# Reworked start-up of the feed-forward block: order of the setup loads, weight and bias splitting, warm-up clears and setup semaphores

A Trainium2 kernel in raw Bass, reviewed for correctness before it was run.

## The reference

~~~python
import numpy as np
import jax
import jax.numpy as jnp
def _softmax(x, axis=-1):
    return jax.nn.softmax(x, axis=axis)
def _gelu(x):
    return jax.nn.gelu(x, approximate=True)
def _silu(x):
    return jax.nn.silu(x)
def _sigmoid(x):
    return jax.nn.sigmoid(x)
def _layernorm(x, axis=-1, eps=1e-05):
    m = jnp.mean(x, axis=axis, keepdims=True)
    v = jnp.var(x, axis=axis, keepdims=True)
    return (x - m) / jnp.sqrt(v + eps)
def _scatter_add(tgt, idx, src, axis=0):
    return tgt.at[idx].add(src)
def _segment_sum(src, seg, n):
    return jax.ops.segment_sum(src, seg, n)
kernel_name = 'mk_sandwich_d1_jaxref_r2_2a031b'
def setup_inputs(seed: int=0):
    np.random.seed(seed)
    _w = jnp.asarray
    def _L0_attn_setup():
        import jax, jax.numpy as jnp
        import numpy as np
        NEG = 10000.0
        key = jax.random.key(seed)
        ks = jax.random.split(key, 5)
        B, S, D = (2, 1024, 512)
        std = 1.0 / np.sqrt(D)
        return {'x': jax.random.normal(ks[0], (B, S, D), dtype=jnp.float32), 'Wq': jax.random.normal(ks[1], (D, D), dtype=jnp.float32) * std, 'bq': jnp.zeros((D,), jnp.float32), 'Wk': jax.random.normal(ks[2], (D, D), dtype=jnp.float32) * std, 'bk': jnp.zeros((D,), jnp.float32), 'Wv': jax.random.normal(ks[3], (D, D), dtype=jnp.float32) * std, 'bv': jnp.zeros((D,), jnp.float32), 'Wo': jax.random.normal(ks[4], (D, D), dtype=jnp.float32) * std, 'bo': jnp.zeros((D,), jnp.float32)}
    _L0_attn_in = _L0_attn_setup()
    def _L0_ffn_setup():
        import jax, jax.numpy as jnp
        import numpy as np
        B, L, C1, C2, K, K_IN = (4, 512, 512, 512, 32, 32)
        BN_EPS = 1e-05
        def _gated_bottleneck(x2d, conv_w, conv_b, gamma, beta, lin_w, lin_b):
            n = x2d.shape[0]
            g = conv_w.shape[0]
            xc = jnp.einsum('ngf,gf->ng', x2d.reshape(n, g, 4), conv_w) + conv_b
            mean = jnp.mean(xc, axis=0)
            var = jnp.mean((xc - mean) ** 2, axis=0)
            xn = (xc - mean) * jax.lax.rsqrt(var + BN_EPS) * gamma + beta
            xa = jax.nn.gelu(xn, approximate=False)
            return xa @ lin_w.T + lin_b
        key = jax.random.key(seed)
        ks = jax.random.split(key, 8)
        g = C1 // 4
        w_std = (2.0 / C2) ** 0.5
        lin_std = (1.0 / g) ** 0.5
        return {'x': jax.random.normal(ks[0], (B, L, C1), jnp.float32), 'weight': jax.random.normal(ks[1], (C1, C2), jnp.float32) * w_std, 'bias': jnp.zeros((C2,), jnp.float32), 'so_conv_w': jax.random.normal(ks[2], (g, 4), jnp.float32) * 0.5, 'so_conv_b': jnp.zeros((g,), jnp.float32), 'so_gamma': jnp.ones((g,), jnp.float32), 'so_beta': jnp.zeros((g,), jnp.float32), 'so_lin_w': jax.random.normal(ks[3], (C2, g), jnp.float32) * lin_std, 'so_lin_b': jnp.zeros((C2,), jnp.float32), 'si_conv_w': jax.random.normal(ks[4], (g, 4), jnp.float32) * 0.5, 'si_conv_b': jnp.zeros((g,), jnp.float32), 'si_gamma': jnp.ones((g,), jnp.float32), 'si_beta': jnp.zeros((g,), jnp.float32), 'si_lin_w': jax.random.normal(ks[5], (C1, g), jnp.float32) * lin_std, 'si_lin_b': jnp.zeros((C1,), jnp.float32)}
    _L0_ffn_in = _L0_ffn_setup()
    _d = {'L0_attn_x': _L0_attn_in['x'], 'L0_attn_Wq': _L0_attn_in['Wq'], 'L0_attn_bq': _L0_attn_in['bq'], 'L0_attn_Wk': _L0_attn_in['Wk'], 'L0_attn_bk': _L0_attn_in['bk'], 'L0_attn_Wv': _L0_attn_in['Wv'], 'L0_attn_bv': _L0_attn_in['bv'], 'L0_attn_Wo': _L0_attn_in['Wo'], 'L0_attn_bo': _L0_attn_in['bo'], 'L0_ffn_weight': _L0_ffn_in['weight'], 'L0_ffn_bias': _L0_ffn_in['bias'], 'L0_ffn_so_conv_w': _L0_ffn_in['so_conv_w'], 'L0_ffn_so_conv_b': _L0_ffn_in['so_conv_b'], 'L0_ffn_so_gamma': _L0_ffn_in['so_gamma'], 'L0_ffn_so_beta': _L0_ffn_in['so_beta'], 'L0_ffn_so_lin_w': _L0_ffn_in['so_lin_w'], 'L0_ffn_so_lin_b': _L0_ffn_in['so_lin_b'], 'L0_ffn_si_conv_w': _L0_ffn_in['si_conv_w'], 'L0_ffn_si_conv_b': _L0_ffn_in['si_conv_b'], 'L0_ffn_si_gamma': _L0_ffn_in['si_gamma'], 'L0_ffn_si_beta': _L0_ffn_in['si_beta'], 'L0_ffn_si_lin_w': _L0_ffn_in['si_lin_w'], 'L0_ffn_si_lin_b': _L0_ffn_in['si_lin_b']}
    _x0 = _d['L0_attn_x']
    _d['L0_attn_x'] = jax.random.normal(jax.random.fold_in(jax.random.key(seed), 1), (4, 2048, 512), dtype=_x0.dtype)
    del _x0
    return _d
def reference(L0_attn_x, L0_attn_Wq, L0_attn_bq, L0_attn_Wk, L0_attn_bk, L0_attn_Wv, L0_attn_bv, L0_attn_Wo, L0_attn_bo, L0_ffn_weight, L0_ffn_bias, L0_ffn_so_conv_w, L0_ffn_so_conv_b, L0_ffn_so_gamma, L0_ffn_so_beta, L0_ffn_so_lin_w, L0_ffn_so_lin_b, L0_ffn_si_conv_w, L0_ffn_si_conv_b, L0_ffn_si_gamma, L0_ffn_si_beta, L0_ffn_si_lin_w, L0_ffn_si_lin_b):
    def _L0_attn_ref(x, Wq, bq, Wk, bk, Wv, bv, Wo, bo):
        import jax, jax.numpy as jnp
        import numpy as np
        NEG = 10000.0
        q = jax.nn.relu(x @ Wq + bq)
        k = jax.nn.relu(x @ Wk + bk)
        v = jax.nn.relu(x @ Wv + bv)
        D = q.shape[-1]
        e = jnp.einsum('bqd,bkd->bqk', q, k) / jnp.sqrt(jnp.float32(D))
        S = e.shape[-1]
        causal = (jnp.arange(S)[None, :] > jnp.arange(S)[:, None]).astype(e.dtype)
        e = e - NEG * causal[None, :, :]
        e = jnp.exp(e - jnp.max(e, axis=-1, keepdims=True))
        attn = e / jnp.sum(e, axis=-1, keepdims=True)
        y = jnp.einsum('bqk,bkd->bqd', attn, v)
        return jax.nn.relu(y @ Wo + bo)
    def _L0_ffn_ref(x, weight, bias, so_conv_w, so_conv_b, so_gamma, so_beta, so_lin_w, so_lin_b, si_conv_w, si_conv_b, si_gamma, si_beta, si_lin_w, si_lin_b):
        import jax, jax.numpy as jnp
        import numpy as np
        B, L, C1, C2, K, K_IN = (4, 512, 512, 512, 32, 32)
        BN_EPS = 1e-05
        def _gated_bottleneck(x2d, conv_w, conv_b, gamma, beta, lin_w, lin_b):
            n = x2d.shape[0]
            g = conv_w.shape[0]
            xc = jnp.einsum('ngf,gf->ng', x2d.reshape(n, g, 4), conv_w) + conv_b
            mean = jnp.mean(xc, axis=0)
            var = jnp.mean((xc - mean) ** 2, axis=0)
            xn = (xc - mean) * jax.lax.rsqrt(var + BN_EPS) * gamma + beta
            xa = jax.nn.gelu(xn, approximate=False)
            return xa @ lin_w.T + lin_b
        b, l, c1 = x.shape
        c2 = weight.shape[1]
        x2d = x.reshape(b * l, c1)
        bi = jnp.arange(b)[:, None, None]
        li = jnp.arange(l)[None, :, None]
        score_out = jax.nn.softmax(_gated_bottleneck(x2d, so_conv_w, so_conv_b, so_gamma, so_beta, so_lin_w, so_lin_b).reshape(b, l, c2), axis=-1)
        s_v_out, s_i_out = jax.lax.top_k(score_out, K)
        full = jnp.einsum('blc,co->blo', x, weight)
        out_k = jnp.take_along_axis(full, s_i_out, axis=-1) * s_v_out
        out_branch = jnp.zeros((b, l, c2), x.dtype).at[bi, li, s_i_out].add(out_k)
        score_in = jax.nn.softmax(_gated_bottleneck(x2d, si_conv_w, si_conv_b, si_gamma, si_beta, si_lin_w, si_lin_b).reshape(b, l, c1), axis=-1)
        s_v_in, s_i_in = jax.lax.top_k(score_in, K_IN)
        x_gated = jnp.take_along_axis(x, s_i_in, axis=-1) * s_v_in
        x_sparse = jnp.zeros((b, l, c1), x.dtype).at[bi, li, s_i_in].add(x_gated)
        in_branch = jnp.einsum('blc,co->blo', x_sparse, weight)
        return out_branch + in_branch + bias
    x = L0_attn_x
    x = x + _layernorm(_L0_attn_ref(_layernorm(x, axis=-1), L0_attn_Wq, L0_attn_bq, L0_attn_Wk, L0_attn_bk, L0_attn_Wv, L0_attn_bv, L0_attn_Wo, L0_attn_bo), axis=-1)
    x = x + _layernorm(_L0_ffn_ref(_layernorm(x, axis=-1), L0_ffn_weight, L0_ffn_bias, L0_ffn_so_conv_w, L0_ffn_so_conv_b, L0_ffn_so_gamma, L0_ffn_so_beta, L0_ffn_so_lin_w, L0_ffn_so_lin_b, L0_ffn_si_conv_w, L0_ffn_si_conv_b, L0_ffn_si_gamma, L0_ffn_si_beta, L0_ffn_si_lin_w, L0_ffn_si_lin_b), axis=-1)
    return x
_drawn_inputs = setup_inputs
def setup_inputs(seed=0):
    import zlib
    import numpy as np
    out = dict(_drawn_inputs(seed))
    spreads = {'L0_attn_bq': (0.0, 0.8),
     'L0_attn_bk': (0.0, 0.8),
     'L0_attn_bv': (0.0, 0.1),
     'L0_attn_bo': (0.0, 0.1),
     'L0_ffn_bias': (0.0, 0.1),
     'L0_ffn_so_conv_b': (0.0, 0.8),
     'L0_ffn_so_gamma': (1.0, 0.6),
     'L0_ffn_so_beta': (0.0, 0.8),
     'L0_ffn_so_lin_b': (0.0, 0.8),
     'L0_ffn_si_conv_b': (0.0, 0.8),
     'L0_ffn_si_gamma': (1.0, 0.6),
     'L0_ffn_si_beta': (0.0, 0.8),
     'L0_ffn_si_lin_b': (0.0, 0.8)}
    factors = {'L0_ffn_weight': 3.065,
     'L0_ffn_so_conv_w': 4.731,
     'L0_ffn_so_lin_w': 4.507,
     'L0_ffn_si_conv_w': 4.934,
     'L0_ffn_si_lin_w': 4.665}
    for name, (base, spread) in spreads.items():
        noise = np.random.default_rng([zlib.crc32(name.encode()), seed]).standard_normal(out[name].shape)
        drawn = base * np.exp(spread * noise) if base else spread * noise
        out[name] = jnp.asarray(drawn.astype(out[name].dtype))
    for name, factor in factors.items():
        out[name] = (out[name] * factor).astype(out[name].dtype)
    return out
~~~

## The kernel before

This version passed the check below.

Parts that the change does not touch are left out, as marked.

~~~python
from contextlib import ExitStack
import numpy as np
import concourse.bass as bass
from concourse import mybir
F32 = mybir.dt.float32
F16 = mybir.dt.float16
ALU = mybir.AluOpType
ACT = mybir.ActivationFunctionType
AX = mybir.AxisListType
P = 128
B, S, D = 4, 2048, 512
G = D // 4
C = D // P
TILES = S // P
GROUP = 4
GROUPS = TILES // GROUP
TOPK = 32
EPS = 1e-5
NEG = 10000.0
W_SCALE = 2.0 ** 8
A_SCALE = 2.0 ** 5
P_SCALE = 2.0 ** 13
QKV_DOWN = A_SCALE / (W_SCALE * W_SCALE)
S_SCALE = 1.0 / (A_SCALE * A_SCALE * float(np.sqrt(np.float32(D))))
Y_DOWN = 1.0 / P_SCALE
O_DOWN = 1.0 / (A_SCALE * W_SCALE)
L_DOWN = 1.0 / (A_SCALE * W_SCALE)
FF_SCALE = W_SCALE * W_SCALE
SIDE = 8
def chunks_of(t):
    return t // GROUP + 1
CHUNKS = sum(chunks_of(t) for t in range(TILES))
# ... lines 33 to 41 left out
def layer_block(nc, x, wqkvo, bqk, bv, bo, ffw, ffb, linw, linb, convw, chan, ident, negid, mask, out):
    ctx = ExitStack()
    with ctx:
        def sem(name):
            return ctx.enter_context(nc.semaphore(name))
        def sig(name, per, late=0, step=1):
            return Signal(sem(name), per, late, step)
        x1_d = nc.dram_tensor("x1_scratch", [(B + 1) * TILES + GROUP, P, D], F32, kind="Internal").ap()
        h2_d = nc.dram_tensor("h2_scratch", [(B + 1) * TILES, P, D], F32, kind="Internal").ap()
        xc_d = nc.dram_tensor("xc_scratch", [(B + 1) * TILES, P, 2 * P], F32, kind="Internal").ap()
        x_t = x.rearrange("b (t p) d -> (b t) p d", p=P)
        out_t = out.rearrange("b (t p) d -> (b t) p d", p=P)
        psum = ctx.enter_context(nc.psum_tensor("psum", [P, 8, 512], F32))
        T_BANK = [psum[:, n, :] for n in (0, 1)]
        M_BANK = [psum[:, n, :] for n in (2, 3, 4, 5)]
        Y_BANK = [psum[:, n, :] for n in (6, 7)]
        def keep(name, shape, dt):
            return ctx.enter_context(nc.sbuf_tensor(name, shape, dt))
# ... lines 60 to 63 left out
        with ExitStack() as actx:
            def sa(name, shape, dt):
                return actx.enter_context(nc.sbuf_tensor(name, shape, dt))
# ... lines 67 to 101 left out
            ve2 = sa("ve2", [P, 1], F32)
            rs2 = sa("rs2", [P, 2, 2], F32)
            st3 = sa("st3", [P, 6], F32)
            mv3 = sa("mv3", [P, 2, 2], F32)
            ve3 = sa("ve3", [P, 1], F32)
            rs3 = sa("rs3", [P, 2, 1], F32)
        with ExitStack() as bctx:
            def sc(name, shape, dt):
                return bctx.enter_context(nc.sbuf_tensor(name, shape, dt))
            fw = sc("fw", [P, 2, C, D], F16)
            lw = sc("lw", [P, 2, 2, D], F16)
            lb = sc("lb", [2, 2, D], F16)
            lb_raw = sc("lb_raw", [1, 2, D], F32)
            lb_half = sc("lb_half", [1, 2, 2, D], F16)
            ones = sc("ones", [2, P], F16)
            ffb_b = sc("ffb_b", [P, D], F32)
            nid = sc("nid", [P, P], F16)
            wstage = sc("wstage", [P, C, D], F32)
            lstage = sc("lstage", [P, 2, D], F32)
            bn_mv = sc("bn_mv", [P, 2, 2], F32)
            bn_ve = sc("bn_ve", [P, 2], F32)
            bn_sc = sc("bn_sc", [P, 2], F32)
            bn_bi = sc("bn_bi", [P, 2], F32)
            xcg = sc("xcg", [P, 2, GROUP, 2, P], F32)
            xa = sc("xa", [P, GROUP, 2, P], F32)
            xaT = sc("xaT", [P, 2, 2, GROUP, 2, P], F16)
            h2 = sc("h2", [P, 4, D], F32)
            x1 = sc("x1", [P, 4, D], F32)
# ... lines 130 to 192 left out
        T_ITEMS = len(t_items)
# ... lines 194 to 275 left out
        with nc.Block() as block:
            @block.sync
            def _(sp):
                for s in signals_of["sp"]:
                    s.prime(sp)
                sp.dma_start(idn[:], ident).then_inc(const_in, 16)
                for dst, src in ((bqk_s[:], bqk), (bv_b[:], bv)):
                    sp.dma_start(dst, src).then_inc(bias_in, 16)
                w_stage = v[:].rearrange("p h t n -> p (h t n)").bitcast(F32).rearrange("p (w c n) -> p w c n", w=4, c=C)
                def load_x(b, g):
# ... lines 286 to 321 left out
                for dst, src in ((chan_s[:], chan), (bo_b[:], bo), (cw_b[:], convw), (mask_s[:], mask)):
                    sp.dma_start(dst, src).then_inc(const_in, 16)
                sp.wait_ge(setup_pool, 2)
                sp.dma_start(h2_d[TILES - GROUP], hb[:, 0, :]).then_inc(row_out, 16)
# ... lines 326 to 473 left out
            def _(act):
# ... lines 475 to 477 left out
                def weight_hi(w):
                    act.wait_ge(w_in[w], 16)
                    nc.scalar.activation(w_hi[:, w], w_stage[:, w], ACT.Copy, scale=W_SCALE).then_inc(setup_act, 1)
                def hi_half(b, step, dst, scale):
                    act.wait_ge(t_ps.sem, t_at(t_ps, b, step))
                    src = t_bank(step)[:, 0:dst.shape[-1]] if len(dst.shape) == 2 else t_bank(step).rearrange("p (c n) -> p c n", c=C)
                    nc.scalar.activation(dst, src, ACT.Copy, scale=scale).then_inc(t_hi.sem, 1)
                def hi_h(b, t):
                    j = t % GROUP
                    hi_half(b, ("hT", t), hT[(t // GROUP) % 2][:, 0, :, P * j:P * (j + 1)], W_SCALE)
                def relu_kq(b, g, kind, c):
# ... lines 489 to 496 left out
                    nc.scalar.activation(dst[:, 0, c, 512 * g:512 * (g + 1)], m_bank(step), ACT.Relu, bias=bias,
                                         scale=QKV_DOWN).then_inc(kq_ev.sem, 1)
                def hi_v(b, t):
                    act.wait_ge(v_ev.sem, v_ev.at(b, t))
# ... lines 501 to 504 left out
                def normed(b, t):
                    act.wait_ge(rs2_ok.sem, rs2_ok.at(b, t))
                    nc.scalar.activation(ob[:, t % 2, :], ob[:, t % 2, :], ACT.Identity, bias=rs2[:, t % 2, 1:2],
                                         scale=rs2[:, t % 2, 0:1]).then_inc(n_ok.sem, 1)
                def conv_out(b, t):
                    act.wait_ge(x_ps.sem, x_ps.at(b, t))
# ... lines 511 to 577 left out
            def _(dve):
# ... lines 579 to 581 left out
                def weight_lo(n, w):
                    dve.wait_ge(setup_act, n + 1)
                    nc.vector.scalar_tensor_tensor(w_lo[:, w], w_stage[:, w], W_SCALE, w_hi[:, w], ALU.mult, ALU.subtract) \
                        .then_inc(setup_dve, 1)
                def lo_half(b, step, dst, hi, scale):
                    dve.wait_ge(t_hi.sem, t_at(t_hi, b, step))
                    src = t_bank(step)[:, 0:dst.shape[-1]] if len(dst.shape) == 2 else t_bank(step).rearrange("p (c n) -> p c n", c=C)
                    nc.vector.scalar_tensor_tensor(dst, src, scale, hi, ALU.mult, ALU.subtract).then_inc(t_lo.sem, 1)
                def lo_h(b, t):
                    j, h = t % GROUP, hT[(t // GROUP) % 2]
# ... lines 592 to 597 left out
                def ln_norm(b, g):
                    dve.wait_ge(ln_rs.sem, ln_rs.at(b, g))
                    for j in range(GROUP):
                        nc.vector.tensor_scalar(xg[:, j, :], xg[:, j, :], mv1[:, g % 2, j, 0:1], rs1[:, g % 2, j:j + 1],
                                                ALU.subtract, ALU.mult).then_inc(hn_ok.sem, 1)
                def lo_kq(b, g, kind, c):
                    n = 8 * g + 4 * kind + c
                    dst = (kT, qT)[kind][:, :, c, 512 * g:512 * (g + 1)]
                    dve.wait_ge(kq_ev.sem, kq_ev.at(b, n))
                    nc.vector.tensor_tensor(dst[:, 1], raw[:, n % 2, :], dst[:, 0], ALU.subtract).then_inc(kq_lo.sem, 1)
                def bias_v(b, g, j):
                    t = GROUP * g + j
# ... lines 610 to 635 left out
                def second_norm(b, t):
# ... lines 637 to 639 left out
                    nc.vector.tensor_scalar(hb[:, t % 2, :], xr[:, t % 4, :], mv3[:, t % 2, 0:1], rs3[:, t % 2, 0:1],
                                            ALU.subtract, ALU.mult).then_inc(h2_ok.sem, 1)
                def convolution(b, t, r):
                    dve.wait_ge(h2_ok.sem, h2_ok.at(b, t))
                    dve.wait_ge(xc_ok.sem, xc_ok.at(b, 2 * t + r - 1))
                    nc.vector.tensor_tensor(prod[:], hb[:, t % 2, :], cw_b[:, r, :], ALU.mult).then_inc(pr_ok.sem, 1)
                    dve.wait_ge(pr_ok.sem, pr_ok.at(b, 2 * t + r))
                    dve.wait_ge(x_ps.sem, x_ps.at(b, t - 2))
# ... lines 648 to 767 left out
            def _(pool):
                for s in signals_of["pool"]:
                    s.prime(pool)
                nc.gpsimd.memset(expo[:], -0.5).then_inc(setup_pool, 1)
                def ln_scale(b, g):
                    wait_apart(pool, ln_mv, ln_mv.at(b, GROUP * g + GROUP - 1))
                    nc.gpsimd.tensor_scalar(ve1[:], mv1[:, g % 2, :, 1], EPS, None, ALU.add).then_inc(ln_ve.sem, 1)
                    pool.wait_ge(ln_ve.sem, ln_ve.at(b, g))
                    nc.gpsimd.tensor_tensor(rs1[:, g % 2, :], ve1[:], expo[:, 0:GROUP], ALU.pow).then_inc(ln_rs.sem, 1)
                def attention_scale(b, t):
                    m = mv2[:, t % 2, :]
                    wait_apart(pool, mv2_ok, mv2_ok.at(b, t))
                    nc.gpsimd.tensor_scalar(ve2[:], m[:, 1:2], EPS, None, ALU.add).then_inc(ve2_ok.sem, 1)
                    pool.wait_ge(ve2_ok.sem, ve2_ok.at(b, t))
                    nc.gpsimd.tensor_tensor(rs2[:, t % 2, 0:1], ve2[:], expo[:, 0:1], ALU.pow).then_inc(rsd2_ok.sem, 1)
                    wait_apart(pool, rsd2_ok, rsd2_ok.at(b, t))
                    nc.gpsimd.tensor_scalar(rs2[:, t % 2, 1:2], m[:, 0:1], rs2[:, t % 2, 0:1], -1.0, ALU.mult, ALU.mult) \
                        .then_inc(rs2_ok.sem, 1)
                def residual(b, t):
                    pool.wait_ge(n_ok.sem, n_ok.at(b, t))
                    pool.wait_ge(xr_in[t % 4].sem, xr_in[t % 4].at(b, t // 4))
                    nc.gpsimd.tensor_tensor(xr[:, t % 4, :], ob[:, t % 2, :], xr[:, t % 4, :], ALU.add).then_inc(x1_ok.sem, 1)
                def second_scale(b, t):
                    wait_apart(pool, mv3_ok, mv3_ok.at(b, t))
                    nc.gpsimd.tensor_scalar(ve3[:], mv3[:, t % 2, 1:2], EPS, None, ALU.add).then_inc(ve3_ok.sem, 1)
                    pool.wait_ge(ve3_ok.sem, ve3_ok.at(b, t))
                    nc.gpsimd.tensor_tensor(rs3[:, t % 2, :], ve3[:], expo[:, 0:1], ALU.pow).then_inc(rs3_ok.sem, 1)
                def late_tiles(b, g):
                    if g < 2:
# ... lines 797 to 802 left out
                for a in (yT, ob, xr, hb, xcs, xcT, mv2, mv3, rs2, rs3):
                    nc.gpsimd.memset(a[:], 0.0)
                nc.gpsimd.memset(bn_all[:], 0.0).then_inc(setup_pool, 1)
                pool.wait_ge(setup_pool, 2)
                with pool.Fori(0, B) as b:
# ... lines 808 to 815 left out
                            ln_scale(b + 1, 0)
                        if 0 <= i - 5 < TILES:
                            second_scale(b, i - 5)
                        if 0 <= i - 4 < TILES:
                            residual(b, i - 4)
                for g in range(GROUPS):
                    late_tiles(B, g)
        R = B * TILES // SIDE
        def sig_b(name, per, late=0, step=1):
            return Signal(sem("b_" + name), per, late, step)
        LAG_IN, LAG_Z, LAG_STAT, LAG_NORM, LAG_OUT = 2, 3, 4, 5, 6
        TOP_STEPS = 2 * (2 * (TOPK // 8) - 1)
        setup_b = {e: sem("setup_b_" + e) for e in ("in", "act", "dve", "pool", "lb")}
        xc_in = [sig_b(f"xc_in{n}", 1, step=16) for n in range(2)]
        h2_in = [sig_b(f"h2_in{n}", SIDE // 4, step=16) for n in range(4)]
        x1_in = [sig_b(f"x1_in{n}", SIDE // 4, late=int(n >= 2), step=16) for n in range(4)]
        out_st = [sig_b(f"out_st{n}", SIDE // 2, late=LAG_OUT // 2, step=16) for n in range(2)]
        gelu_ok = sig_b("gelu_ok", 2)
        xa_hi = sig_b("xa_hi", 2)
        xa_lo = sig_b("xa_lo", 2)
        lg_ps = sig_b("lg_ps", 2 * SIDE)
        mx_ok = sig_b("mx_ok", 2 * SIDE)
        nmx_ok = sig_b("nmx_ok", 2 * SIDE)
        e8_ok = sig_b("e8_ok", 2 * SIDE)
        ex_ok = sig_b("ex_ok", 2 * SIDE)
# ... lines 841 to 875 left out
        L_BANK = [psum[:, n, :] for n in (0, 1)]
        HT_BANK, XT_BANK = psum[:, 2, :], psum[:, 3, :]
        F_BANK = [psum[:, n, :] for n in (4, 5)]
        I_BANK = [psum[:, n, :] for n in (6, 7)]
        OUT, IN = 0, 1
        def tile_row(r, n):
            return r * -SIDE + (B * TILES - GROUP - GROUP * (n // GROUP) + n % GROUP)
        with nc.Block() as block:
            @block.sync
            def _(sp):
                for s in signals_b["sp"]:
                    s.prime(sp)
                sp.dma_start(wstage[:], ffw.rearrange("(c p) n -> p c n", p=P)).then_inc(setup_b["in"], 16)
                sp.dma_start(lstage[:], linw).then_inc(setup_b["in"], 16)
                sp.dma_start(lb_raw[:], linb).then_inc(setup_b["in"], 16)
                sp.dma_start(ffb_b[:], ffb).then_inc(setup_b["in"], 16)
                sp.dma_start(nid[:], negid).then_inc(setup_b["in"], 16)
                def load_conv(r, side):
                    if side < 2:
                        sp.wait_ge(gelu_ok.sem, gelu_ok.at(r, side - 2))
                    else:
                        sp.wait_ge(gelu_ok.sem, gelu_ok.at(r, 0))
                    rows = xc_d[bass.ds(tile_row(r, GROUP * side) + TILES, GROUP)].rearrange("t p n -> p t n")
                    sp.dma_start(xcg[:, side % 2].rearrange("p t r n -> p t (r n)"), rows).then_inc(xc_in[side % 2].sem, 16)
                def load_h2(r, n):
                    sp.wait_ge(xs_ok.sem, xs_ok.at(r, n - 4))
                    sp.wait_ge(hT_ps.sem, hT_ps.at(r, n - 4))
                    sp.dma_start(h2[:, n % 4, :], h2_d[bass.ds(tile_row(r, n) + TILES, 1)].rearrange("o p n -> (o p) n")) \
                        .then_inc(h2_in[n % 4].sem, 16)
                def load_x1(r, n):
                    sp.wait_ge(out_ok.sem, out_ok.at(r, n - 4))
                    sp.dma_start(x1[:, n % 4, :], x1_d[bass.ds(tile_row(r, n) + TILES, 1)].rearrange("o p n -> (o p) n")) \
                        .then_inc(x1_in[n % 4].sem, 16)
                def store(r, n):
                    sp.wait_ge(out_ok.sem, out_ok.at(r, n))
                    sp.dma_start(out[bass.ds(tile_row(r, n), 1)].rearrange("o p n -> (o p) n"), zn[:, n % 2, :]) \
                        .then_inc(out_st[n % 2].sem, 16)
                load_conv(0, 0)
                sp.wait_ge(setup_b["pool"], 1)
                sp.wait_ge(setup_b["dve"], 1)
                sp.wait_ge(setup_b["act"], 3)
                sp.wait_ge(setup_b["dve"], 4)
                for a in range(2):
                    sp.dma_start(lb[a:a + 1], lb_half[:, a]).then_inc(setup_b["lb"], 16)
                load_h2(0, 0)
                with sp.Fori(0, R) as r:
                    for n in range(SIDE):
                        if n == 0:
                            load_conv(r, 1)
                        if n == GROUP:
                            load_conv(r, 2)
                        load_h2(r, n + 1)
                        load_x1(r, n - 2)
                        store(r, n - LAG_OUT)
                for n in range(LAG_OUT):
                    if n < 2:
                        load_x1(R, n - 2)
                    store(R, n - LAG_OUT)
                sp.wait_ge(h2_in[0].sem, h2_in[0].at(R, 0))
                for s in out_st:
                    sp.wait_ge(s.sem, s.at(R, -1))
            @block.tensor
            def _(pe):
                for s in signals_b["pe"]:
                    s.prime(pe)
                pe.wait_ge(setup_b["in"], 16 * 5)
                pe.wait_ge(setup_b["dve"], 4)
                pe.wait_ge(setup_b["pool"], 1)
                pe.wait_ge(setup_b["lb"], 32)
                def three(outp, n, total, stat, mov, fresh=True):
                    for k, (a, c) in enumerate(((0, 0), (0, 1), (1, 0))):
                        mm = nc.tensor.matmul(outp, stat(a), mov(c), start=(fresh and n == 0 and k == 0),
                                              stop=(n == total - 1 and k == 2))
                    return mm
                def logits(r, n):
                    group, j = (n // GROUP) % 2, n % GROUP
                    pe.wait_ge(xa_lo.sem, xa_lo.at(r, n // GROUP))
                    for s in range(2):
                        pe.wait_ge(ex_ok.sem, ex_ok.at(r, 2 * n - 2 + s))
                        nc.tensor.matmul(L_BANK[s], ones[:], lb[:, s, :], start=True, stop=False)
                        three(L_BANK[s], 0, 1, lambda a: xaT[:, group, a, j, s, :], lambda a: lw[:, s, a, :],
                              fresh=False).then_inc(lg_ps.sem, 1)
                def transposed(src, bank, signal):
                    for c in range(C):
                        mm = nc.tensor.matmul(bank[:, P * c:P * (c + 1)], src[:, P * c:P * (c + 1)], idn[:],
                                              is_transpose=True, start=(c == 0), stop=(c == C - 1), skip_group_check=True)
                    mm.then_inc(signal.sem, 1)
                def less_hi(bank, hi, signal):
                    nc.tensor.matmul(bank, nid[:], hi.rearrange("p c n -> p (c n)"), start=False, stop=True,
                                     skip_group_check=True).then_inc(signal.sem, 1)
# ... lines 966 to 969 left out
                def step(r, n, tail=False):
# ... lines 971 to 986 left out
                        pe.wait_ge(xs_ok.sem, xs_ok.at(r, m))
                        pe.wait_ge(xT_lo.sem, xT_lo.at(r, m - 1))
                        transposed(xs[:, m % 2, :], XT_BANK, xT_ps)
                    if due(LAG_IN):
                        k = n - LAG_IN
                        pe.wait_ge(xT_lo.sem, xT_lo.at(r, k))
                        pe.wait_ge(tin_ok.sem, tin_ok.at(r, k - 2))
                        product(I_BANK[k % 2], xsT[:, k % 2], in_ps)
                    if due(1):
                        pe.wait_ge(xT_hi.sem, xT_hi.at(r, m))
                        less_hi(XT_BANK, xsT[:, m % 2, 0], xm_ps)
                logits(0, 0)
                with pe.Fori(0, R) as r:
                    for n in range(SIDE):
                        step(r, n)
                for n in range(LAG_OUT):
                    step(R, n, tail=True)
            @block.scalar
            def _(act):
                for s in signals_b["act"]:
                    s.prime(act)
                act.wait_ge(setup_b["in"], 16 * 5)
                nc.scalar.activation(fw[:, 0], wstage[:], ACT.Copy, scale=W_SCALE).then_inc(setup_b["act"], 1)
                nc.scalar.activation(lw[:, :, 0, :], lstage[:], ACT.Copy, scale=W_SCALE).then_inc(setup_b["act"], 1)
                nc.scalar.activation(lb_half[:, 0], lb_raw[:], ACT.Copy, scale=W_SCALE).then_inc(setup_b["act"], 1)
                act.wait_ge(setup_b["pool"], 6)
                act.wait_ge(setup_b["dve"], 4)
                def gelu(r, side):
                    slot = side % 2
                    act.wait_ge(xc_in[slot].sem, xc_in[slot].at(r, side // 2))
                    act.wait_ge(xa_lo.sem, xa_lo.at(r, side - 1))
                    for s in range(2):
                        i = nc.scalar.activation(xa[:, :, s, :], xcg[:, slot, :, s, :], ACT.Gelu, bias=bn_bi[:, s:s + 1],
                                                 scale=bn_sc[:, s:s + 1])
                    i.then_inc(gelu_ok.sem, 1)
                    act.wait_ge(gelu_ok.sem, gelu_ok.at(r, side))
                    act.wait_ge(lg_ps.sem, lg_ps.at(r, 2 * (GROUP * (side - 1)) - 1))
                    nc.scalar.activation(xaT[:, slot, 0].rearrange("p t s n -> p (t s n)"),
                                         xa[:].rearrange("p t s n -> p (t s n)"), ACT.Copy, scale=A_SCALE).then_inc(xa_hi.sem, 1)
                def exponentials(r, n):
                    for s in range(2):
                        i = 2 * n + s
                        act.wait_ge(mx_ok.sem, mx_ok.at(r, i))
                        nc.scalar.activation(nmx[:, s:s + 1], m8[:, s, 0:1], ACT.Copy, scale=-L_DOWN).then_inc(nmx_ok.sem, 1)
                    for s in range(2):
                        i = 2 * n + s
# ... lines 1033 to 1036 left out
                        nc.scalar.activation(ex[:, n % 4, s, :], L_BANK[s], ACT.Exp, bias=nmx[:, s:s + 1], scale=L_DOWN,
                                             accum_out=den[:, n % 2, s:s + 1]).then_inc(ex_ok.sem, 1)
                def half(r, k, before, bank, dst, after):
                    act.wait_ge(before.sem, before.at(r, k))
                    nc.scalar.activation(dst, bank.rearrange("p (c n) -> p c n", c=C), ACT.Copy, scale=W_SCALE) \
                        .then_inc(after.sem, 1)
                def step(r, n, tail=False):
# ... lines 1044 to 1068 left out
                    if due(LAG_STAT):
# ... lines 1070 to 1072 left out
                        act.wait_ge(zsq_ok.sem, zsq_ok.at(r, k - 1))
                        nc.scalar.activation(junk[:], z, ACT.Copy, accum_out=zsum[:, k % 2:k % 2 + 1]).then_inc(zsum_ok.sem, 1)
                        act.wait_ge(zsum_ok.sem, zsum_ok.at(r, k))
                        nc.scalar.activation(zneg[:, k % 4:k % 4 + 1], zsum[:, k % 2:k % 2 + 1], ACT.Copy, scale=-1.0 / D) \
                            .then_inc(zneg_ok.sem, 1)
                        act.wait_ge(zneg_ok.sem, zneg_ok.at(r, k))
                        nc.scalar.activation(junk[:], z, ACT.Square, bias=zneg[:, k % 4:k % 4 + 1],
                                             accum_out=zsq[:, k % 2:k % 2 + 1]).then_inc(zsq_ok.sem, 1)
                    if due(LAG_NORM):
                        k = n - LAG_NORM
                        act.wait_ge(zsc_ok.sem, zsc_ok.at(r, k))
                        act.wait_ge(out_st[k % 2].sem, out_st[k % 2].at(r, k // 2 - 1))
                        nc.scalar.activation(zn[:, k % 2, :], zz[:, k % 8, :], ACT.Identity, bias=zsc[:, k % 2, 1:2],
                                             scale=zsc[:, k % 2, 0:1]).then_inc(zn_ok.sem, 1)
                    if not tail and n == 1:
                        gelu(r, 1)
                    if not tail and n == GROUP + 1:
                        gelu(r, 2)
                gelu(0, 0)
                exponentials(0, 0)
                with act.Fori(0, R) as r:
                    for n in range(SIDE):
                        step(r, n)
                for n in range(LAG_OUT):
                    step(R, n, tail=True)
            @block.vector
            def _(dve):
                for s in signals_b["dve"]:
                    s.prime(dve)
                for a in (ex, rest, h2T, xsT, zn):
                    nc.vector.memset(a[:], 0.0)
                nc.vector.memset(ones[:], A_SCALE)
                for s in range(2):
                    i = nc.vector.bn_aggr(bn_mv[:, s, :], bn_all[:, TILES:, s, :])
                i.then_inc(setup_b["dve"], 1)
                dve.wait_ge(setup_b["in"], 16 * 5)
                nc.vector.tensor_scalar(ffb_b[:], ffb_b[:], FF_SCALE, None, ALU.mult)
                for n, (dst, src, hi) in enumerate(((fw[:, 1], wstage[:], fw[:, 0]), (lw[:, :, 1, :], lstage[:], lw[:, :, 0, :]),
                                                    (lb_half[:, 1], lb_raw[:], lb_half[:, 0]))):
                    dve.wait_ge(setup_b["act"], n + 1)
                    nc.vector.scalar_tensor_tensor(dst, src, W_SCALE, hi, ALU.mult, ALU.subtract).then_inc(setup_b["dve"], 1)
                dve.wait_ge(setup_b["pool"], 1)
                def gelu_lo(r, side):
                    dve.wait_ge(xa_hi.sem, xa_hi.at(r, side))
                    hi, lo = (xaT[:, side % 2, a].rearrange("p t s n -> p (t s n)") for a in range(2))
                    nc.vector.scalar_tensor_tensor(lo, xa[:].rearrange("p t s n -> p (t s n)"), A_SCALE, hi, ALU.mult,
                                                   ALU.subtract).then_inc(xa_lo.sem, 1)
                def largest(r, n):
                    for s in range(2):
                        wait_apart(dve, lg_ps, lg_ps.at(r, 2 * n + s))
                        nc.vector.max(m8[:, s, :], L_BANK[s]).then_inc(mx_ok.sem, 1)
                def step(r, n):
                    first = TOP_STEPS * n
                    def remove(k, s, dst, eight, src):
                        if k == 0:
                            dve.wait_ge(ex_ok.sem, ex_ok.at(r, 2 * n + s))
                        if k == 6:
                            dve.wait_ge(sel_ok.sem, sel_ok.at(r, 2 * (n - 2) + 1))
                        wait_apart(dve, top_ok, top_ok.at(r, first + 2 * k + s - 2))
                        nc.vector.match_replace(dst, eight, src, 0.0).then_inc(top_ok.sem, 1)
                    def next_eight(k, s, dst, src):
                        wait_apart(dve, top_ok, top_ok.at(r, first + 2 * k + s - 2))
                        nc.vector.max(dst, src).then_inc(top_ok.sem, 1)
                    for s in range(2):
                        remove(0, s, cut[:, s, 0, :], e8[:, s, :], ex[:, n % 4, s, :])
# ... lines 1138 to 1141 left out
                    dve.wait_ge(ex_ok.sem, ex_ok.at(r, 2 * n + 1))
                    nc.vector.reciprocal(rden[:, n % 4, :], den[:, n % 2, :]).then_inc(rden_ok.sem, 1)
                    largest(r, n + 1)
                    for s in range(2):
                        next_eight(3, s, c8[:, s, 1, :], cut[:, s, 1, :])
                    for s in range(2):
                        remove(4, s, cut[:, s, 0, :], c8[:, s, 1, :], cut[:, s, 1, :])
                    if n == 2:
                        gelu_lo(r, 1)
                    if n == GROUP + 2:
                        gelu_lo(r, 2)
                    for s in range(2):
                        next_eight(5, s, c8[:, s, 2, :], cut[:, s, 0, :])
                    for s in range(2):
                        remove(6, s, rest[:, n % 2, s, :], c8[:, s, 2, :], cut[:, s, 0, :])
                gelu_lo(0, 0)
                largest(0, 0)
                with dve.Fori(0, R) as r:
                    for n in range(SIDE):
                        step(r, n)
            @block.gpsimd
            def _(pool):
                for s in signals_b["pool"]:
                    s.prime(pool)
                for a in (h2, x1, zz, t_in, rden, zneg, zsc):
                    nc.gpsimd.memset(a[:], 0.0)
                nc.gpsimd.memset(zsq[:], 0.0).then_inc(setup_b["pool"], 1)
                pool.wait_ge(setup_b["dve"], 1)
                for n, op in enumerate((
                        lambda: nc.gpsimd.tensor_scalar(bn_ve[:], bn_mv[:, :, 1], EPS, None, ALU.add),
                        lambda: nc.gpsimd.tensor_tensor(bn_ve[:], bn_ve[:], expo[:, 0:2], ALU.pow),
                        lambda: nc.gpsimd.tensor_tensor(bn_sc[:], bn_ve[:], chan_s[:, :, 1], ALU.mult),
                        lambda: nc.gpsimd.tensor_tensor(bn_bi[:], bn_mv[:, :, 0], bn_sc[:], ALU.mult),
                        lambda: nc.gpsimd.tensor_tensor(bn_bi[:], chan_s[:, :, 2], bn_bi[:], ALU.subtract))):
                    pool.wait_ge(setup_b["pool"], n + 1)
                    op().then_inc(setup_b["pool"], 1)
                pool.wait_ge(setup_b["dve"], 2)
                def step(r, n, tail=False):
                    def due(lag):
                        return not tail or n - lag < 0
                    if due(1):
                        k = n - 1
                        top = TOP_STEPS * (k + 1) - 1
                        slot = k % 2
                        pool.wait_ge(top_ok.sem, top_ok.at(r, top))
                        pool.wait_ge(xs_ok.sem, xs_ok.at(r, k - 2))
                        nc.gpsimd.tensor_tensor(sel[:, slot, IN, :], ex[:, k % 4, IN, :], rest[:, slot, IN, :], ALU.subtract) \
                            .then_inc(sel_ok.sem, 1)
                        pool.wait_ge(sel_ok.sem, sel_ok.at(r, 2 * k))
                        pool.wait_ge(xT_ps.sem, xT_ps.at(r, k - 2))
                        pool.wait_ge(h2_in[k % 4].sem, h2_in[k % 4].at(r, k // 4))
                        nc.gpsimd.tensor_tensor(xs[:, slot, :], sel[:, slot, IN, :], h2[:, k % 4, :], ALU.mult).then_inc(xs_ok.sem, 1)
                        pool.wait_ge(t1_ok.sem, t1_ok.at(r, k - 2))
                        nc.gpsimd.tensor_tensor(sel[:, slot, OUT, :], ex[:, k % 4, OUT, :], rest[:, slot, OUT, :], ALU.subtract) \
                            .then_inc(sel_ok.sem, 1)
                        pool.wait_ge(sel_ok.sem, sel_ok.at(r, 2 * k + 1))
                        pool.wait_ge(tf_ok.sem, tf_ok.at(r, k))
                        nc.gpsimd.tensor_tensor(zz[:, k % 8, :], zz[:, k % 8, :], sel[:, slot, OUT, :], ALU.mult).then_inc(t1_ok.sem, 1)
                    if due(LAG_Z):
                        k = n - LAG_Z
                        z = zz[:, k % 8, :]
                        pool.wait_ge(tin_ok.sem, tin_ok.at(r, k))
                        pool.wait_ge(t1_ok.sem, t1_ok.at(r, k))
                        nc.gpsimd.tensor_tensor(z, z, t_in[:, k % 2, :], ALU.add).then_inc(z0_ok.sem, 1)
                        pool.wait_ge(z0_ok.sem, z0_ok.at(r, k))
                        nc.gpsimd.tensor_tensor(z, z, ffb_b[:], ALU.add).then_inc(z_ok.sem, 1)
                    if due(LAG_NORM):
                        k = n - LAG_NORM
# ... lines 1210 to 1212 left out
                        pool.wait_ge(zvar_ok.sem, zvar_ok.at(r, k))
                        nc.gpsimd.tensor_tensor(zsc[:, k % 2, 0:1], zvar[:], expo[:, 0:1], ALU.pow).then_inc(zrs_ok.sem, 1)
                        pool.wait_ge(zrs_ok.sem, zrs_ok.at(r, k))
                        nc.gpsimd.tensor_tensor(zsc[:, k % 2, 1:2], zneg[:, k % 4:k % 4 + 1], zsc[:, k % 2, 0:1], ALU.mult) \
                            .then_inc(zsc_ok.sem, 1)
                    if due(LAG_OUT):
                        k = n - LAG_OUT
                        pool.wait_ge(zn_ok.sem, zn_ok.at(r, k))
                        pool.wait_ge(x1_in[k % 4].sem, x1_in[k % 4].at(r, k // 4))
                        nc.gpsimd.tensor_tensor(zn[:, k % 2, :], zn[:, k % 2, :], x1[:, k % 4, :], ALU.add).then_inc(out_ok.sem, 1)
                with pool.Fori(0, R) as r:
                    for n in range(SIDE):
# ... lines 1225 to 1227 left out
OUT_ROWS = B * TILES + 8
def kernel(**inputs):
# ... lines 1230 to 1235 left out
    def columns(v):
        return v.reshape(-1, P).T
    ident = np.eye(P, dtype=np.float32)
    negid = (-np.eye(P) / W_SCALE).astype(np.float16)
    mask = np.zeros((P, 512), np.float32)
    mask[:, 384:] = np.where(np.arange(P)[None, :] > np.arange(P)[:, None], -NEG / S_SCALE, 0.0)
    arrays = {
        "x": a("attn_x"),
        "wqkvo": np.stack([a("attn_W" + w) for w in "qkvo"]),
        "bqk": np.ascontiguousarray(np.stack([columns(a("attn_b" + w)) for w in "qk"], 1)),
        "bv": rows(a("attn_bv")), "bo": rows(a("attn_bo")),
        "ffw": a("ffn_weight"), "ffb": rows(a("ffn_bias")),
        "linw": np.ascontiguousarray(np.stack([a("ffn_so_lin_w").T, a("ffn_si_lin_w").T], 1)),
        "linb": np.stack([a("ffn_so_lin_b"), a("ffn_si_lin_b")])[None],
        "convw": np.ascontiguousarray(np.stack([rows(a("ffn_so_conv_w").ravel()), rows(a("ffn_si_conv_w").ravel())], 1)),
        "chan": np.ascontiguousarray(np.stack([np.stack([a(f"ffn_{s}_{n}") for n in ("conv_b", "gamma", "beta")], 1)
                                               for s in ("so", "si")], 1)),
        "ident": ident, "negid": negid, "mask": mask,
    }
    nc = bacc.Bacc("TRN2", target_bir_lowering=False, num_devices=1)
    aps = [nc.dram_tensor(n, v.shape, mybir.dt.from_np(v.dtype), kind="ExternalInput").ap() for n, v in arrays.items()]
    out = nc.dram_tensor("out", [OUT_ROWS, P, D], F32, kind="ExternalOutput").ap()
    layer_block(nc, *aps, out)
    r = run_bass_kernel_spmd(nc, [arrays], core_ids=[0])
    return np.asarray(r.results[0]["out"])[:B * TILES].reshape(B, S, D)
~~~

## The change

The change shortens the start of the second block by letting the first gelu and logits run before the large feed-forward weight has arrived. Loads are split into a small early set (`lin`) and a large late set (`ffw`), and each engine waits only for what its next work needs. The two bias rows are now built in place on two partitions from a duplicated input, using a column of the identity as a per-partition selector, so the SBUF-to-SBUF copies of `lb_half` disappear. The warm-up clears shrink to the slots that negative tile numbers read before anything writes them.

~~~diff
--- before.py
+++ after.py
@@ -110,10 +110,10 @@
                 return bctx.enter_context(nc.sbuf_tensor(name, shape, dt))
             fw = sc("fw", [P, 2, C, D], F16)
             lw = sc("lw", [P, 2, 2, D], F16)
             lb = sc("lb", [2, 2, D], F16)
-            lb_raw = sc("lb_raw", [1, 2, D], F32)
-            lb_half = sc("lb_half", [1, 2, 2, D], F16)
+            lb_raw = sc("lb_raw", [2, 2, D], F32)
+            lb_hi = sc("lb_hi", [2, 2, D], F16)
             ones = sc("ones", [2, P], F16)
             ffb_b = sc("ffb_b", [P, D], F32)
             nid = sc("nid", [P, P], F16)
             wstage = sc("wstage", [P, C, D], F32)
@@ -824,9 +824,9 @@
         def sig_b(name, per, late=0, step=1):
             return Signal(sem("b_" + name), per, late, step)
         LAG_IN, LAG_Z, LAG_STAT, LAG_NORM, LAG_OUT = 2, 3, 4, 5, 6
         TOP_STEPS = 2 * (2 * (TOPK // 8) - 1)
-        setup_b = {e: sem("setup_b_" + e) for e in ("in", "act", "dve", "pool", "lb")}
+        setup_b = {e: sem("setup_b_" + e) for e in ("lin", "ffw", "act", "dve", "pool")}
         xc_in = [sig_b(f"xc_in{n}", 1, step=16) for n in range(2)]
         h2_in = [sig_b(f"h2_in{n}", SIDE // 4, step=16) for n in range(4)]
         x1_in = [sig_b(f"x1_in{n}", SIDE // 4, late=int(n >= 2), step=16) for n in range(4)]
         out_st = [sig_b(f"out_st{n}", SIDE // 2, late=LAG_OUT // 2, step=16) for n in range(2)]
@@ -884,13 +884,8 @@
             @block.sync
             def _(sp):
                 for s in signals_b["sp"]:
                     s.prime(sp)
-                sp.dma_start(wstage[:], ffw.rearrange("(c p) n -> p c n", p=P)).then_inc(setup_b["in"], 16)
-                sp.dma_start(lstage[:], linw).then_inc(setup_b["in"], 16)
-                sp.dma_start(lb_raw[:], linb).then_inc(setup_b["in"], 16)
-                sp.dma_start(ffb_b[:], ffb).then_inc(setup_b["in"], 16)
-                sp.dma_start(nid[:], negid).then_inc(setup_b["in"], 16)
                 def load_conv(r, side):
                     if side < 2:
                         sp.wait_ge(gelu_ok.sem, gelu_ok.at(r, side - 2))
                     else:
@@ -910,15 +905,14 @@
                     sp.wait_ge(out_ok.sem, out_ok.at(r, n))
                     sp.dma_start(out[bass.ds(tile_row(r, n), 1)].rearrange("o p n -> (o p) n"), zn[:, n % 2, :]) \
                         .then_inc(out_st[n % 2].sem, 16)
                 load_conv(0, 0)
-                sp.wait_ge(setup_b["pool"], 1)
-                sp.wait_ge(setup_b["dve"], 1)
-                sp.wait_ge(setup_b["act"], 3)
-                sp.wait_ge(setup_b["dve"], 4)
-                for a in range(2):
-                    sp.dma_start(lb[a:a + 1], lb_half[:, a]).then_inc(setup_b["lb"], 16)
+                for dst, src in ((lstage[:], linw), (lb_raw[:], linb), (nid[:], negid)):
+                    sp.dma_start(dst, src).then_inc(setup_b["lin"], 16)
+                sp.dma_start(wstage[:], ffw.rearrange("(c p) n -> p c n", p=P)).then_inc(setup_b["ffw"], 16)
+                sp.dma_start(ffb_b[:], ffb).then_inc(setup_b["ffw"], 16)
                 load_h2(0, 0)
+                sp.wait_ge(setup_b["pool"], 6)
                 with sp.Fori(0, R) as r:
                     for n in range(SIDE):
                         if n == 0:
                             load_conv(r, 1)
@@ -937,12 +931,10 @@
             @block.tensor
             def _(pe):
                 for s in signals_b["pe"]:
                     s.prime(pe)
-                pe.wait_ge(setup_b["in"], 16 * 5)
-                pe.wait_ge(setup_b["dve"], 4)
-                pe.wait_ge(setup_b["pool"], 1)
-                pe.wait_ge(setup_b["lb"], 32)
+                pe.wait_ge(setup_b["lin"], 16 * 3)
+                pe.wait_ge(setup_b["dve"], 3)
                 def three(outp, n, total, stat, mov, fresh=True):
                     for k, (a, c) in enumerate(((0, 0), (0, 1), (1, 0))):
                         mm = nc.tensor.matmul(outp, stat(a), mov(c), start=(fresh and n == 0 and k == 0),
                                               stop=(n == total - 1 and k == 2))
@@ -995,8 +987,10 @@
                     if due(1):
                         pe.wait_ge(xT_hi.sem, xT_hi.at(r, m))
                         less_hi(XT_BANK, xsT[:, m % 2, 0], xm_ps)
                 logits(0, 0)
+                pe.wait_ge(setup_b["dve"], 5)
+                pe.wait_ge(setup_b["pool"], 6)
                 with pe.Fori(0, R) as r:
                     for n in range(SIDE):
                         step(r, n)
                 for n in range(LAG_OUT):
@@ -1004,14 +998,8 @@
             @block.scalar
             def _(act):
                 for s in signals_b["act"]:
                     s.prime(act)
-                act.wait_ge(setup_b["in"], 16 * 5)
-                nc.scalar.activation(fw[:, 0], wstage[:], ACT.Copy, scale=W_SCALE).then_inc(setup_b["act"], 1)
-                nc.scalar.activation(lw[:, :, 0, :], lstage[:], ACT.Copy, scale=W_SCALE).then_inc(setup_b["act"], 1)
-                nc.scalar.activation(lb_half[:, 0], lb_raw[:], ACT.Copy, scale=W_SCALE).then_inc(setup_b["act"], 1)
-                act.wait_ge(setup_b["pool"], 6)
-                act.wait_ge(setup_b["dve"], 4)
                 def gelu(r, side):
                     slot = side % 2
                     act.wait_ge(xc_in[slot].sem, xc_in[slot].at(r, side // 2))
                     act.wait_ge(xa_lo.sem, xa_lo.at(r, side - 1))
@@ -1087,10 +1075,20 @@
                     if not tail and n == 1:
                         gelu(r, 1)
                     if not tail and n == GROUP + 1:
                         gelu(r, 2)
+                act.wait_ge(setup_b["lin"], 16 * 3)
+                nc.scalar.activation(lw[:, :, 0, :], lstage[:], ACT.Copy, scale=W_SCALE).then_inc(setup_b["act"], 1)
+                nc.scalar.activation(lb_raw[:], lb_raw[:], ACT.Copy, scale=W_SCALE).then_inc(setup_b["act"], 1)
+                act.wait_ge(setup_b["act"], 2)
+                nc.scalar.activation(lb_hi[:], lb_raw[:], ACT.Copy).then_inc(setup_b["act"], 1)
+                act.wait_ge(setup_b["pool"], 5)
                 gelu(0, 0)
+                act.wait_ge(setup_b["ffw"], 16 * 2)
+                nc.scalar.activation(fw[:, 0], wstage[:], ACT.Copy, scale=W_SCALE).then_inc(setup_b["act"], 1)
                 exponentials(0, 0)
+                act.wait_ge(setup_b["pool"], 6)
+                act.wait_ge(setup_b["dve"], 5)
                 with act.Fori(0, R) as r:
                     for n in range(SIDE):
                         step(r, n)
                 for n in range(LAG_OUT):
@@ -1098,21 +1096,20 @@
             @block.vector
             def _(dve):
                 for s in signals_b["dve"]:
                     s.prime(dve)
-                for a in (ex, rest, h2T, xsT, zn):
-                    nc.vector.memset(a[:], 0.0)
-                nc.vector.memset(ones[:], A_SCALE)
                 for s in range(2):
                     i = nc.vector.bn_aggr(bn_mv[:, s, :], bn_all[:, TILES:, s, :])
                 i.then_inc(setup_b["dve"], 1)
-                dve.wait_ge(setup_b["in"], 16 * 5)
-                nc.vector.tensor_scalar(ffb_b[:], ffb_b[:], FF_SCALE, None, ALU.mult)
-                for n, (dst, src, hi) in enumerate(((fw[:, 1], wstage[:], fw[:, 0]), (lw[:, :, 1, :], lstage[:], lw[:, :, 0, :]),
-                                                    (lb_half[:, 1], lb_raw[:], lb_half[:, 0]))):
-                    dve.wait_ge(setup_b["act"], n + 1)
-                    nc.vector.scalar_tensor_tensor(dst, src, W_SCALE, hi, ALU.mult, ALU.subtract).then_inc(setup_b["dve"], 1)
-                dve.wait_ge(setup_b["pool"], 1)
+                for a in (ex[:, 3], rest[:, 1], h2T[:, 1], xsT[:, 0], zn[:, 0]):
+                    nc.vector.memset(a, 0.0)
+                nc.vector.memset(ones[:], -A_SCALE)
+                dve.wait_ge(setup_b["act"], 1)
+                nc.vector.scalar_tensor_tensor(lw[:, :, 1, :], lstage[:], W_SCALE, lw[:, :, 0, :], ALU.mult, ALU.subtract) \
+                    .then_inc(setup_b["dve"], 1)
+                dve.wait_ge(setup_b["act"], 3)
+                nc.vector.scalar_tensor_tensor(lb[:], lb_hi[:], idn[0:2, 1:2], lb_raw[:], ALU.mult, ALU.subtract) \
+                    .then_inc(setup_b["dve"], 1)
                 def gelu_lo(r, side):
                     dve.wait_ge(xa_hi.sem, xa_hi.at(r, side))
                     hi, lo = (xaT[:, side % 2, a].rearrange("p t s n -> p (t s n)") for a in range(2))
                     nc.vector.scalar_tensor_tensor(lo, xa[:].rearrange("p t s n -> p (t s n)"), A_SCALE, hi, ALU.mult,
@@ -1154,29 +1151,36 @@
                         next_eight(5, s, c8[:, s, 2, :], cut[:, s, 0, :])
                     for s in range(2):
                         remove(6, s, rest[:, n % 2, s, :], c8[:, s, 2, :], cut[:, s, 0, :])
                 gelu_lo(0, 0)
+                dve.wait_ge(setup_b["ffw"], 16 * 2)
+                nc.vector.tensor_scalar(ffb_b[:], ffb_b[:], FF_SCALE, None, ALU.mult).then_inc(setup_b["dve"], 1)
                 largest(0, 0)
+                dve.wait_ge(setup_b["act"], 4)
+                nc.vector.scalar_tensor_tensor(fw[:, 1], wstage[:], W_SCALE, fw[:, 0], ALU.mult, ALU.subtract) \
+                    .then_inc(setup_b["dve"], 1)
+                dve.wait_ge(setup_b["pool"], 6)
                 with dve.Fori(0, R) as r:
                     for n in range(SIDE):
                         step(r, n)
             @block.gpsimd
             def _(pool):
                 for s in signals_b["pool"]:
                     s.prime(pool)
-                for a in (h2, x1, zz, t_in, rden, zneg, zsc):
-                    nc.gpsimd.memset(a[:], 0.0)
-                nc.gpsimd.memset(zsq[:], 0.0).then_inc(setup_b["pool"], 1)
                 pool.wait_ge(setup_b["dve"], 1)
                 for n, op in enumerate((
                         lambda: nc.gpsimd.tensor_scalar(bn_ve[:], bn_mv[:, :, 1], EPS, None, ALU.add),
                         lambda: nc.gpsimd.tensor_tensor(bn_ve[:], bn_ve[:], expo[:, 0:2], ALU.pow),
                         lambda: nc.gpsimd.tensor_tensor(bn_sc[:], bn_ve[:], chan_s[:, :, 1], ALU.mult),
                         lambda: nc.gpsimd.tensor_tensor(bn_bi[:], bn_mv[:, :, 0], bn_sc[:], ALU.mult),
                         lambda: nc.gpsimd.tensor_tensor(bn_bi[:], chan_s[:, :, 2], bn_bi[:], ALU.subtract))):
-                    pool.wait_ge(setup_b["pool"], n + 1)
+                    if n:
+                        pool.wait_ge(setup_b["pool"], n)
                     op().then_inc(setup_b["pool"], 1)
-                pool.wait_ge(setup_b["dve"], 2)
+                for a in (h2[:, 3], x1[:], zz[:, 3:7], t_in[:, 1], rden[:], zneg[:], zsc[:]):
+                    nc.gpsimd.memset(a, 0.0)
+                nc.gpsimd.memset(zsq[:], 0.0).then_inc(setup_b["pool"], 1)
+                pool.wait_ge(setup_b["dve"], 4)
                 def step(r, n, tail=False):
                     def due(lag):
                         return not tail or n - lag < 0
                     if due(1):
@@ -1245,9 +1249,9 @@
         "bqk": np.ascontiguousarray(np.stack([columns(a("attn_b" + w)) for w in "qk"], 1)),
         "bv": rows(a("attn_bv")), "bo": rows(a("attn_bo")),
         "ffw": a("ffn_weight"), "ffb": rows(a("ffn_bias")),
         "linw": np.ascontiguousarray(np.stack([a("ffn_so_lin_w").T, a("ffn_si_lin_w").T], 1)),
-        "linb": np.stack([a("ffn_so_lin_b"), a("ffn_si_lin_b")])[None],
+        "linb": np.stack([np.stack([a("ffn_so_lin_b"), a("ffn_si_lin_b")])] * 2),
         "convw": np.ascontiguousarray(np.stack([rows(a("ffn_so_conv_w").ravel()), rows(a("ffn_si_conv_w").ravel())], 1)),
         "chan": np.ascontiguousarray(np.stack([np.stack([a(f"ffn_{s}_{n}") for n in ("conv_b", "gamma", "beta")], 1)
                                                for s in ("so", "si")], 1)),
         "ident": ident, "negid": negid, "mask": mask,
~~~

## The check

The check is the build for the chip, then a run in the instruction-level simulator with its race detector on. The run must end, and the outputs must be finite and agree with the reference within bounds. The ways it can end:

A. it passes
B. a data race: two accesses to the same memory (SBUF, PSUM or DRAM) that nothing orders, a PSUM bank conflict among them
C. a semaphore race: a wait that different increments can meet, or an increment or clear that is not ordered with a wait and can change what the wait sees
D. deadlock or hang: instructions wait on each other for ever, whether the build finds the cycle, the simulator stops, or the run times out
E. NaN or inf turns up in an output or on the way
F. wrong values: finite, but they differ from the reference by more than the check allows
G. a read of memory that was never written or still holds another tile's data, or an access out of bounds
H. the build refuses the kernel: no space, an operand or instruction that the hardware rules do not allow, or a check of the builder such as low-precision accumulation
I. the chip stops the program with an error

## The review, before the run

**Semaphore counts.**
- `lin` takes three loads, 48, and both waits ask for 48. `ffw` takes two, 32, and both waits ask for 32. No wait sits at a partial sum of loads in flight.
- `act`: lw high 1, scaled `lb_raw` 2, `lb_hi` 3, fw high 4. ScalarE waits for 2 before reading `lb_raw`. VectorE waits for 1, 3 and 4 before the matching operations.
- `dve`: `bn_aggr` 1, lw low 2, `lb` 3, `ffb_b` 4, fw low 5. PE needs 3 for `logits(0, 0)` and 5 before the loop. GpSimd needs 1 for `bn_mv` and 4 for `ffb_b`.
- `pool`: five batch-norm operations, then `zsq` makes 6. ScalarE waits for 5 before `gelu(0, 0)`, so `bn_sc` and `bn_bi` are ready.
- Each of these three semaphores has a single incrementing engine.

**Deadlock.** `bn_aggr` waits for nothing in this block. The chain is pool 5, gelu, `gelu_lo`, logits, `largest`, exponentials. ScalarE issues fw high before `exponentials(0, 0)`, and VectorE issues `largest` before waiting for act 4, so neither blocks the other. Pool 6 depends only on dve 1. No cycle.

**Bias numerics.** `idn[0:2, 1:2]` is [0, 1].
- Partition 0 gives 0·hi − raw = −raw, stored as −hi.
- Partition 1 gives hi − raw = −lo.
- With `ones` at −32 the product is 32·(hi + lo), the old value at the same scale.
- `linb` is now [2, 2, 512], matching `lb_raw`. `idn` is loaded without a cast from an fp32 array, and its use in `transposed` shows that it outlives the first block.

**Warm-up slots in trip 0.** These deserve most suspicion because whole-buffer clears became partial.
- k=−1: `ex[:, 3]`, `rest[:, 1]`, `h2[:, 3]` and `h2T[:, 1]` are cleared. `zz[:, 7]` is not. It must come from the lag-1 F product, which GpSimd awaits through `tf_ok.at(r, k)`.
- k=−2: `xsT[:, 0]` is cleared. `xsT[:, 1]` is written by the k=−1 transpose in step 0 before step 1 uses it.
- k=−3 reads `zz[:, 5]` and `t_in[:, 1]`. In step 1, k=−2 reads `zz[:, 6]`, and `t_in[:, 0]` was written at lag 2.
- k=−4 reads `zz[:, 4]`. k=−5 reads `zz[:, 3]`, `zneg[:, 3]` and `zsq[:, 1]`. The slice `3:7` covers 3, 4, 5 and 6.
- k=−6 reads `zn[:, 0]` and `x1[:, 2]`. `zn[:, 1]` is written at k=−5 one step before use.

**Races.**
- `load_h2(0, 0)` no longer waits for a clear, but it writes slot 0 and only slot 3 is cleared. Loads into `h2[:, 3]` and `x1` follow SP's wait for pool 6.
- `exponentials(0, 0)` writes `ex[:, 0]`, disjoint from the cleared slot 3.
- GpSimd no longer waits directly on its own clears. Its first loop operation reads `ex` and `rest`, ordered by dve 4. It then waits for `sel_ok.at(r, 2 * k)`, raised by that operation, before touching `h2[:, 3]`. GpSimd's later completion implies that its earlier clears are done; the old code relied on the same rule, signalling only the `zsq` clear.
- `rden` is written by VectorE after pool 6. ScalarE enters the loop after pool 6 and dve 5.
- `rest[:, 1]` is rewritten only after the `sel_ok` wait, which follows GpSimd's dve 4.
- PE reads `fw` after dve 5, which follows act 4. `nid` is covered by `lin`.
- First-block buffers reused here are separated by the block boundary, as before. Setup loads already wrote into that space without a wait.

**PSUM.** The early logits use banks 0 and 1 under the same `lg_ps`, `mx_ok` and `ex_ok` chain. Nothing else is in those banks then.

**Space and legality.** `lb_raw` keeps its 4 KiB per partition and `lb_hi` is half of `lb_half`. Every operand of the new bias operation starts at partition 0, and its scalar is fp32 [2, 1].

**Least trusted place:** the narrowed clears, especially `zz[:, 7]` and `t_in[:, 0]`, because their writers are in lines left out. The cleared `h2T[:, 1]`, the visible lags and the waits agree on when those writers run.

Chances: A 0.88, B 0.04, C 0.01, D 0.01, E 0.02, F 0.01, G 0.02, H 0.01, I 0.00.

Forecast: A

## The result

The version passed the check.

## An earlier try

An earlier version of this change read memory that it had not written, or went out of bounds:

~~~text
RuntimeError: Attempt to read data for sbuf tensor zn (id: 73) accessed memory that's potentially conflicting with
  - work (line 66, 
~~~

From that version to this one:

~~~diff
--- before.py
+++ after.py
@@ -1094,19 +1094,19 @@
                 for n in range(LAG_OUT):
                     step(R, n, tail=True)
             @block.vector
             def _(dve):
                 for s in signals_b["dve"]:
                     s.prime(dve)
                 for s in range(2):
                     i = nc.vector.bn_aggr(bn_mv[:, s, :], bn_all[:, TILES:, s, :])
                 i.then_inc(setup_b["dve"], 1)
-                for a in (ex[:, 3], rest[:, 1], h2T[:, 1], xsT[:, 0]):
+                for a in (ex[:, 3], rest[:, 1], h2T[:, 1], xsT[:, 0], zn[:, 0]):
                     nc.vector.memset(a, 0.0)
                 nc.vector.memset(ones[:], -A_SCALE)
                 dve.wait_ge(setup_b["act"], 1)
                 nc.vector.scalar_tensor_tensor(lw[:, :, 1, :], lstage[:], W_SCALE, lw[:, :, 0, :], ALU.mult, ALU.subtract) \
                     .then_inc(setup_b["dve"], 1)
                 dve.wait_ge(setup_b["act"], 3)
                 nc.vector.scalar_tensor_tensor(lb[:], lb_hi[:], idn[0:2, 1:2], lb_raw[:], ALU.mult, ALU.subtract) \
                     .then_inc(setup_b["dve"], 1)
                 def gelu_lo(r, side):
@@ -1170,19 +1170,19 @@
                 for n, op in enumerate((
                         lambda: nc.gpsimd.tensor_scalar(bn_ve[:], bn_mv[:, :, 1], EPS, None, ALU.add),
                         lambda: nc.gpsimd.tensor_tensor(bn_ve[:], bn_ve[:], expo[:, 0:2], ALU.pow),
                         lambda: nc.gpsimd.tensor_tensor(bn_sc[:], bn_ve[:], chan_s[:, :, 1], ALU.mult),
                         lambda: nc.gpsimd.tensor_tensor(bn_bi[:], bn_mv[:, :, 0], bn_sc[:], ALU.mult),
                         lambda: nc.gpsimd.tensor_tensor(bn_bi[:], chan_s[:, :, 2], bn_bi[:], ALU.subtract))):
                     if n:
                         pool.wait_ge(setup_b["pool"], n)
                     op().then_inc(setup_b["pool"], 1)
-                for a in (h2[:, 3], x1[:], zz[:, 2:7], t_in[:, 1], rden[:], zneg[:], zsc[:]):
+                for a in (h2[:, 3], x1[:], zz[:, 3:7], t_in[:, 1], rden[:], zneg[:], zsc[:]):
                     nc.gpsimd.memset(a, 0.0)
                 nc.gpsimd.memset(zsq[:], 0.0).then_inc(setup_b["pool"], 1)
                 pool.wait_ge(setup_b["dve"], 4)
                 def step(r, n, tail=False):
                     def due(lag):
                         return not tail or n - lag < 0
                     if due(1):
                         k = n - 1
                         top = TOP_STEPS * (k + 1) - 1
~~~

## Why

**The narrowed clears were the risky part, and one was once missing.** In trip 0 the lags give negative tile numbers, so some slots are read before any tile writes them. The first block's buffers have been released by then. The earlier try did not clear `zn` and stopped on "Attempt to read data for sbuf tensor zn (id: 73)", in conflict with a buffer named `work`.

The count agrees. At `n = 0`, GpSimd's `LAG_OUT` step has `k = -6`, so its add reads `zn[:, 0]`. ScalarE's `LAG_NORM` step has `k = -5` there and writes `zn[:, 1]`. It first writes `zn[:, 0]` at `n = 1`. The passing version adds `zn[:, 0]` to VectorE's clears. That clear precedes the operation raising `dve` to 4, and GpSimd waits with `pool.wait_ge(setup_b["dve"], 4)`. ScalarE enters its loop after `dve` 5.

The same diff narrows `zz[:, 2:7]` to `zz[:, 3:7]`. Dropping a clear cannot cure a read of `zn`, so the added clear is the cure. Slot 2 would be `k = -6`, and no visible step reads `zz` at lag 6.

**The other partial clears, at step 0 unless stated.**
- `k = -1` reads `ex[:, 3]`, `rest[:, 1]` and `h2[:, 3]`, all cleared.
- The `k = -2` product reads `xsT[:, 0]`, cleared.
- `k = -3` reads `zz[:, 5]` and `t_in[:, 1]`; `k = -4` reads `zz[:, 4]`; `k = -5` reads `zz[:, 3]`. At `n = 1`, lag 3 reads `zz[:, 6]`. The range `3:7` covers these four slots exactly.
- Starting at 4 would leave slot 3 unwritten before `LAG_NORM` reads it (not run).

**Clears against loads.** `load_h2(0, 0)` no longer waits for GpSimd's clears, but it fills slot 0 and only `h2[:, 3]` is cleared. Every `x1` load and the load of `h2[:, 3]` come after `sp.wait_ge(setup_b["pool"], 6)`. Clearing all of `h2` would have put the clear in a race with that first load (not run).

**Loads and counts.** `lin` totals 48 and `ffw` 32, and each wait asks for the full total. A combined semaphore with a wait for 48 could have been met by increments from the large loads (not run). The `zsq` clear now raises `pool` last. Therefore 5 means `bn_bi` is ready and 6 means `zsq` and the clears before it are done.

**Order without a cycle.** On ScalarE, the `fw[:, 0]` copy precedes `exponentials(0, 0)`. On VectorE, `largest(0, 0)` precedes `dve.wait_ge(setup_b["act"], 4)`. Had both pairs been swapped, ScalarE's exponentials would wait for `mx_ok` from `largest`, which sits behind VectorE's wait for `act` 4. The copy giving 4 would then sit behind the exponentials (not run). One swap alone would not close a cycle.

**The bias rows.** `idn[0:2, 1:2]` is 0 on partition 0 and 1 on partition 1. `lb` therefore holds −hi and −lo, and `nc.vector.memset(ones[:], -A_SCALE)` restores the sign: −32·(−hi − lo) = 32·(hi + lo). Leaving `ones` positive would have negated the bias (not run). ScalarE waits for `act` 2 before reading the scaled `lb_raw`, and VectorE waits for 3.

**Not settled.** The `Signal` class, the writers of `zz[:, 7]` and `t_in[:, 0]`, the reader of `h2T[:, 1]`, and ScalarE's binding of `z` at lag 4 (taken above to be `zz[:, k % 8, :]`, as in GpSimd's step) are in lines left out. The tool text is cut off, so the failing instruction comes from the count. Only the `zn` clear was tested by a run without it. No time was shown for either version.

## On a chip

The pass does not show how the unsignalled clears behave on silicon: of GpSimd's warm-up clears only the `zsq` one raises a semaphore, and SP's later loads into `x1` and `h2[:, 3]` rely on it to cover the others. This rests on the code and on the Trainium skill's GPSIMD Engine Reference, which says a wait is gated by the completion of the instruction carrying the semaphore and that consecutive Pool instructions are no barrier between the cores. No chip run is shown.

## The review in hindsight

The forecast was right. The deciding step was to work the lags out to slots for negative tiles instead of judging the shorter clear lists as a whole. Its line "k=−6 reads `zn[:, 0]` and `x1[:, 2]`" names the very slot whose missing clear stopped the earlier try. The following remark, that `zn[:, 1]` is written at `k = -5` one step before use, explains why half the buffer is enough.

It also named the narrowed clears as the least trusted place, which matches where the earlier try failed. Its two named doubts, `zz[:, 7]` and `t_in[:, 0]`, depend on writers in lines left out, and it said so. The bias arithmetic, semaphore totals and engine order agree with the printed code, and no real error shows in them.

## What to carry to other kernels

When a whole-buffer clear is narrowed to slots, list for the first trip every reader at every lag, reduce its tile number by the buffer's slot count, and check that a clear or an earlier write covers it and is ordered before the read. A single slot left out was enough to make the simulator refuse the read here, because the bytes still belonged to a released buffer. When clears or waits move later, also check each load now issued before them against the exact slots being cleared.
